# A change to a kernel

A Trainium2 kernel in raw Bass. Each change is traced through the code before it is run; then its result is given, and at the end why.

## The inputs

From the reference program:

~~~python
kernel_name = 'mk_vit_tower_cls_d1_tok_img768_r4_4e0fca'
~~~

The reference program's inputs, by name, type and shape:

~~~text
x: float32 [64, 224, 224, 3]
cls_tok: float32 [1, 1, 192]
L0_tok_W: float32 [192, 768]
L0_tok_b: float32 [192]
L0_tok_cls_token: float32 [1, 1, 192]
L0_tok_pos_embed: float32 [1, 197, 192]
L0_attn_W_attn: float32 [192, 576]
L0_attn_b_attn: float32 [576]
L0_attn_W_proj: float32 [192, 192]
L0_attn_b_proj: float32 [192]
L0_ffn_phi: float32 [64, 16, 192]
L0_ffn_ln_g: float32 [64, 192]
L0_ffn_ln_b: float32 [64, 192]
L0_ffn_w1: float32 [64, 192, 384]
L0_ffn_b1: float32 [64, 384]
L0_ffn_w2: float32 [64, 384, 192]
L0_ffn_b2: float32 [64, 192]
~~~

## The kernel

This version passes the check below. Parts that the changes do not touch are left out, as marked.

~~~python
from contextlib import ExitStack
# ... lines 2 to 7 stand in the diff
def vit_tower(
    nc: bass.Bass,
    x: bass.AP,
    cls_tok: bass.AP,
    W: bass.AP,
    b: bass.AP,
    cls_token: bass.AP,
    pos_embed: bass.AP,
    W_attn: bass.AP,
    b_attn: bass.AP,
    W_proj: bass.AP,
    b_proj: bass.AP,
    phi: bass.AP,
    ln_g: bass.AP,
    ln_b: bass.AP,
    w1: bass.AP,
    b1: bass.AP,
    w2: bass.AP,
    b2: bass.AP,
    out: bass.AP,
):
    B, IMG, _, CH = x.shape
    EMB, PD = W.shape
    PATCH = 16
    SIDE = IMG // PATCH
# ... lines 33 to 38 stand in the diff
    HEADS = 12
    WIN = 6
    HS = EMB // HEADS
    HG = 4
    GROUPS = HEADS // HG
    FC = 96
    NX, NPX, _ = phi.shape
    SLOTS = NX * NPX
    SJ = SLOTS // 128
    HID = w1.shape[2]
    HC = HID // 128
    ROWS = B * NPX
    RJ = ROWS // 128
    KC = PD // 128
    CAUS = 3 * TT
    SCALE = float(HS) ** -0.5
    NEG = -1.0e30
    EPS = 1e-5
    EPS_NORM = 1e-6
    assert TOK == 2 * TT and EMB == 2 * FC and SJ * 16 == 128 and RJ == 8 and B % 2 == 0 and NX % 2 == 0
    ctx = ExitStack()
    with ctx:
        def sb(name, shape, dtype=F32):
            return ctx.enter_context(nc.sbuf_tensor(name, shape, dtype))
        def sbp(phase, name, shape, dtype=F32):
            return phase.enter_context(nc.sbuf_tensor(name, shape, dtype))
        def sem(name):
            return ctx.enter_context(nc.semaphore(name))
        def wait_past(eng, signal, value):
            if not (isinstance(value, int) and value <= 0):
                eng.wait_ge(signal, value)
        ctx.enter_context(nc.allow_non_contiguous_dma(reason="small biases, transposed once"))
        xs_d = nc.dram_tensor("xs_scratch", (NX, B, NPX, EMB), F32, kind="Internal").ap()
        ys_d = nc.dram_tensor("ys_scratch", (NX, B, NPX, EMB), F32, kind="Internal").ap()
        ct_d = nc.dram_tensor("combine_scratch", (B, 128, SJ * TOK), F32, kind="Internal").ap()
        h2_d = nc.dram_tensor("residual_scratch", (B, TT, 2 * EMB), F32, kind="Internal").ap()
        ps = ctx.enter_context(nc.psum_tensor("ps", [128, 8, 512], F32))
        ident = sb("ident", [128, 128])
# ... lines 77 to 83 stand in the diff
        posb = sb("posb", [TT, 2, EMB])
        phiT = sb("phiT", [FC, 2, SJ, 128])
# ... lines 86 to 91 stand in the diff
        phase_a = ExitStack()
        ctx.enter_context(phase_a)
        xin = sbp(phase_a, "xin", [HP, 2, PD])
        xT = sbp(phase_a, "xT", [128, KC, TOK])
        h = sbp(phase_a, "h", [TT, 2, EMB])
        hb = sbp(phase_a, "hb", [TT, 2, EMB])
        st1 = sbp(phase_a, "st1", [TT, 2, 6])
        mv1 = sbp(phase_a, "mv1", [TT, 2, 2])
        ve1 = sbp(phase_a, "ve1", [TT, 2])
# ... lines 101 to 108 stand in the diff
        PT = sbp(phase_a, "PT", [TT, 3, HEADS, TT])
        rden = sbp(phase_a, "rden", [TT, 2, HEADS])
        on = sbp(phase_a, "on", [TT, 2, EMB])
        onT = sbp(phase_a, "onT", [FC, 2, TOK])
        h2 = sbp(phase_a, "h2", [TT, 2, EMB])
        st2 = sbp(phase_a, "st2", [TT, 2, 6])
        mv2 = sbp(phase_a, "mv2", [TT, 2, 2])
        ve2 = sbp(phase_a, "ve2", [TT, 2])
        rs2 = sbp(phase_a, "rs2", [TT, 2])
        xn2 = sbp(phase_a, "xn2", [TT, 2, EMB + 1])
        xn2T = sbp(phase_a, "xn2T", [FC, 2, TOK])
        LT = sbp(phase_a, "LT", [128, SJ, TOK])
        slot_max = sbp(phase_a, "slot_max", [128, SJ])
        tok_part = sbp(phase_a, "tok_part", [128, TOK])
        tok_max = sbp(phase_a, "tok_max", [TT, 2])
        tok_bc = sbp(phase_a, "tok_bc", [128, TOK])
        tok_diag = sbp(phase_a, "tok_diag", [TT, 2, TT])
        Td = sbp(phase_a, "Td", [128, SJ, TOK])
        CT = sbp(phase_a, "CT", [128, SJ, TOK])
        E = sbp(phase_a, "E", [TT, 2, SLOTS])
        rz = sbp(phase_a, "rz", [128, SJ])
        xs = sbp(phase_a, "xs", [128, SJ, EMB])
        DMA_LOADS = sem("setup_loaded")
        wraw = S[0:FC, :, :].rearrange("p a c -> p (a c)")[:, 0:2 * PD].rearrange("p (h f) -> p h f", h=2)
        wre = PT[0:FC, :, :, :].rearrange("p a b c -> p (a b c)")[:, 0:2 * PD].rearrange("p (h f) -> p h f", h=2)
        phin = LT[:, :, :].rearrange("p a c -> p (a c)")[:, 0:SJ * EMB].rearrange("p (j d) -> p j d", j=SJ)
        phisq = Td[:, :, :].rearrange("p a c -> p (a c)")[:, 0:SJ * EMB].rearrange("p (j d) -> p j d", j=SJ)
# ... lines 136 to 141 stand in the diff
        braw = E[0:NX, 0, EMB:2 * EMB]
        b1raw = E[0:NX, 1, 0:HID]
        s_memset = sem("setup_memset")
        s_ident = sem("setup_ident")
        s_maskset = sem("setup_maskset")
        s_reorder = sem("setup_reorder")
        s_phisq = sem("setup_phisq")
        s_par2 = sem("setup_parity2")
        s_par = sem("setup_parity")
        s_phisum = sem("setup_phisum")
        s_phieps = sem("setup_phieps")
        s_phipow = sem("setup_phipow")
        s_newton = sem("setup_newton")
        s_phin = sem("setup_phin")
        s_sT = sem("setup_transposed")
        s_sE = sem("setup_evacuated")
        s_posb = sem("setup_posb")
        N_LOADS = 0
        with nc.Block() as blk:
            loads = [
                (wraw, W.rearrange("(h p) f -> p h f", p=FC)),
                (watt[0:FC, :, :], W_attn.rearrange("(h p) f -> p h f", p=FC)),
                (watt[FC:FC + 1, 0, :], b_attn.unsqueeze(0)),
                (wproj[:, :, :], W_proj.rearrange("(h p) f -> p h f", p=FC)),
                (phin, phi.rearrange("n p d -> (n p) d").rearrange("(q j) d -> q j d", j=SJ)),
                (graw, ln_g), (braw, ln_b), (b1raw, b1),
                (bproj[:, :], b_proj.partition_broadcast(TT)),
                (posb[1:TT, 0, :], pos_embed[0, 0:TT - 1, :]),
                (posb[:, 1, :], pos_embed[0, TT - 1:TOK - 1, :]),
                (posadd[0:1, 0, :], cls_tok[0]),
                (posadd[1:2, 0, :], cls_token[0]),
                (posadd[2:TT, 0, :], b.partition_broadcast(TT - 2)),
                (posadd[:, 1, :], b.partition_broadcast(TT)),
            ]
            N_LOADS = len(loads)
            @blk.sync
            def _(sp):
                sp.wait_ge(s_memset, 1)
                for dst, src in loads:
                    sp.dma_start(dst, src).then_inc(DMA_LOADS, 16)
# ... lines 182 to 204 stand in the diff
                dve.memset(vaug[:, :, HEADS:, :], 0.0)
                dve.memset(xn2[:, :, :], 1.0)
                dve.memset(xn1T[FC:FC + 1, 0, :], 1.0)
# ... lines 208 to 214 stand in the diff
                for hh in range(2):
# ... lines 216 to 228 stand in the diff
                dve.tensor_scalar(phirs, ps[:, 0:4, 0:2 * EMB].rearrange("p k (j d) -> p k j d", j=2),
                                  EPS_NORM, None, ALU.add).then_inc(s_phieps, 1)
                dve.wait_ge(s_phipow, 1)
                dve.reciprocal(phihalf, phihalf).then_inc(s_newton, 1)
                dve.wait_ge(s_newton, 1)
                dve.tensor_tensor(phisq, phihalf, phihalf, ALU.mult).then_inc(s_newton, 1)
                dve.wait_ge(s_newton, 2)
                dve.scalar_tensor_tensor(out=phisq, in0=phisq, scalar=-0.5, in1=phirs, op0=ALU.mult,
                                         op1=ALU.mult).then_inc(s_newton, 1)
                dve.wait_ge(s_newton, 3)
                dve.scalar_tensor_tensor(out=phihalf, in0=phisq, scalar=1.5, in1=phihalf, op0=ALU.add,
                                         op1=ALU.mult).then_inc(s_newton, 1)
                dve.wait_ge(s_newton, 4)
                dve.tensor_tensor(phin, phin, phihalf, ALU.mult).then_inc(s_phin, 1)
                dve.wait_ge(s_sT, 1)
                dve.tensor_copy(WT[:, :, :], ps[:, 4:7, 0:2 * EMB].rearrange("p k (c e) -> p k c e", c=2)
                                ).then_inc(s_sE, 1)
                dve.wait_ge(s_sT, 2)
                dve.tensor_copy(gT[:, :, :], ps[0:FC, 7, 0:2 * NX].rearrange("p (c n) -> p c n", c=2))
                dve.tensor_copy(bT[:, :, :], ps[0:FC, 7, 2 * NX:4 * NX].rearrange("p (c n) -> p c n", c=2))
                dve.tensor_copy(b1T[:, :, :], ps[:, 7, 4 * NX:7 * NX].rearrange("p (c n) -> p c n", c=HC)
                                ).then_inc(s_sE, 1)
                dve.wait_ge(s_sT, 3)
                dve.tensor_copy(phiT[:, :, :, :], ps[0:FC, 0:4, :].rearrange("p k n -> p (k n)")
                                ).then_inc(s_sE, 1)
            @blk.scalar
            def _(act):
                act.wait_ge(s_phieps, 1)
                act.activation(phihalf, phirs, ACT.Sqrt).then_inc(s_phipow, 1)
            @blk.tensor
# ... lines 259 to 265 stand in the diff
                                          wre[:, hh, k * 128:(k + 1) * 128], ident[0:FC, 0:FC])
                mm.then_inc(s_sT, 1)
                for n, (src, parts, width) in enumerate(
                        [(graw[:, 0:FC], FC, 0), (graw[:, FC:], FC, 0), (braw[:, 0:FC], FC, 0), (braw[:, FC:], FC, 0)]
                        + [(b1raw[:, c * 128:(c + 1) * 128], 128, 0) for c in range(HC)]):
                    mm = pe.transpose(ps[0:parts, 7, n * NX:(n + 1) * NX], src, ident[0:NX, 0:NX])
                mm.then_inc(s_sT, 1)
                pe.wait_ge(s_par, 1)
                pe.wait_ge(s_phisq, 1)
                for k in range(4):
                    mm = pe.matmul(ps[:, k, 0:2 * EMB], parity, phisq[:, 2 * k:2 * k + 2, :],
                                   start=True, stop=True)
                mm.then_inc(s_phisum, 1)
                pe.wait_ge(s_phin, 1)
                pe.wait_ge(s_phieps, 1)
                for hh in range(2):
                    for j in range(SJ):
                        k = hh * SJ + j
                        mm = pe.transpose(ps[0:FC, k // 4, (k % 4) * 128:(k % 4 + 1) * 128],
                                          phin[:, j, hh * FC:(hh + 1) * FC], ident[:, :])
                mm.then_inc(s_sT, 1)
        x_loaded = sem("x_loaded")
        xT_ready = sem("xT_ready")
        xT_copied = sem("xT_copied")
        Z_ready = sem("Z_ready")
        h_ready = sem("h_ready")
        hb_ready = sem("hb_ready")
        st1_ready = sem("st1_ready")
        mv1_ready = sem("mv1_ready")
        ve1_ready = sem("ve1_ready")
        rs1_ready = sem("rs1_ready")
        xn1_ready = sem("xn1_ready")
# ... lines 298 to 306 stand in the diff
        S_masked = sem("S_masked")
        mx_ready = sem("mx_ready")
        S_shifted = sem("S_shifted")
        P_ready = sem("P_ready")
        PT_ready = sem("PT_ready")
        PT_copied = sem("PT_copied")
        O_ready = sem("O_ready")
        rden_ready = sem("rden_ready")
        on_ready = sem("on_ready")
        onT_ready = sem("onT_ready")
        onT_copied = sem("onT_copied")
        proj_ready = sem("proj_ready")
        h2_ready = sem("h2_ready")
        h2_stored = sem("h2_stored")
        st2_ready = sem("st2_ready")
        mv2_ready = sem("mv2_ready")
        ve2_ready = sem("ve2_ready")
        rs2_ready = sem("rs2_ready")
        xn2_ready = sem("xn2_ready")
        xn2T_ready = sem("xn2T_ready")
        xn2T_copied = sem("xn2T_copied")
        LT_ready = sem("LT_ready")
        LT_copied = sem("LT_copied")
        smax_ready = sem("smax_ready")
        tpart_ready = sem("tpart_ready")
        tpartT_ready = sem("tpartT_ready")
        tmax_ready = sem("tmax_ready")
        tdiag_ready = sem("tdiag_ready")
        tbc_ready = sem("tbc_ready")
        tbc_copied = sem("tbc_copied")
        U_ready = sem("U_ready")
        CT_ready = sem("CT_ready")
        CT_stored = sem("CT_stored")
        Td_ready = sem("Td_ready")
        TdT_ready = sem("TdT_ready")
        E_ready = sem("E_ready")
        Xs_ready = sem("Xs_ready")
        rz_ready = sem("rz_ready")
        xs_ready = sem("xs_ready")
# ... lines 346 to 354 stand in the diff
                pe.wait_ge(x_loaded, (i + 1) * (16 * SIDE))
                wait_past(pe, E_ready, i - 1)
                for k in range(KC):
                    for t in range(2):
                        mm = pe.transpose(ps[:, 3 + k // 2, (k % 2) * NPATCH + t * HP:(k % 2) * NPATCH + (t + 1) * HP],
                                          xin[:, t, k * 128:(k + 1) * 128], ident[0:HP, 0:HP])
                mm.then_inc(xT_ready, 1)
            @staticmethod
            def embed(pe, i):
                pe.wait_ge(xT_copied, i + 1)
                for t in range(2):
                    for k in range(KC):
                        mm = pe.matmul(ps[0:TT, 4, t * EMB:(t + 1) * EMB], xT[:, k, t * TT:(t + 1) * TT],
                                       WT[:, k, :], start=(k == 0), stop=(k == KC - 1))
                mm.then_inc(Z_ready, 1)
            @staticmethod
            def turn(pe, i, src, bank, ready, done):
                pe.wait_ge(ready, i + 1)
                for t in range(2):
                    for c in range(2):
                        mm = pe.transpose(ps[0:FC, bank, c * TOK + t * TT:c * TOK + (t + 1) * TT],
                                          src[:, t, c * FC:(c + 1) * FC], ident[0:TT, 0:TT])
                mm.then_inc(done, 1)
            @staticmethod
            def qk(pe, i, j):
                if j == 0:
                    pe.wait_ge(xn1T_copied, i + 1)
# ... lines 382 to 388 stand in the diff
            @staticmethod
            def v(pe, i):
                wait_past(pe, h2_ready, i)
                for t in range(2):
                    for c in range(2):
                        n = FC + 1 - c
                        mm = pe.matmul(ps[0:TT, 0, t * EMB:(t + 1) * EMB], xn1T[0:n, c, t * TT:(t + 1) * TT],
                                       watt[0:n, c, 2 * EMB:3 * EMB], start=(c == 0), stop=(c == 1))
                mm.then_inc(v_ready, 1)
# ... lines 398 to 413 stand in the diff
                pe.wait_ge(P_ready, i * GROUPS + j + 1)
                if j == 0:
                    pe.wait_ge(S_masked, (i + 1) * GROUPS * 2)
                elif j == 1:
                    pe.wait_ge(h_ready, embedded)
                else:
                    pe.wait_ge(PT_copied, i * GROUPS + j - 1)
                for c in range(3):
                    for g in range(HG):
                        mm = pe.transpose(ps[0:TT, 3 * (j % 2) + c, g * TT:(g + 1) * TT],
                                          S[:, HG * j + g, c * TT:(c + 1) * TT], ident[0:TT, 0:TT])
                mm.then_inc(PT_ready, 1)
            @staticmethod
            def weigh(pe, i, part):
                pe.wait_ge(PT_copied, i * GROUPS + 2 + part)
                W1 = HS + 1
                for n in (range(2 * HG), range(2 * HG, HEADS))[part]:
                    for t in range(2):
                        o = ps[0:TT, 3 + t, n * W1:(n + WIN) * W1]
                        for kt in range(t + 1):
                            mm = pe.matmul(o, PT[:, t + kt, n, :], vaug[:, kt, n:n + WIN, :],
                                           start=(kt == 0), stop=(kt == t))
                if part == 1:
                    mm.then_inc(O_ready, 1)
            @staticmethod
            def proj(pe, i):
                pe.wait_ge(onT_copied, i + 1)
                for t in range(2):
                    for c in range(2):
                        mm = pe.matmul(ps[0:TT, 0, t * EMB:(t + 1) * EMB], onT[:, c, t * TT:(t + 1) * TT],
                                       wproj[:, c, :], start=(c == 0), stop=(c == 1))
                mm.then_inc(proj_ready, 1)
        class act_att:
            @staticmethod
            def patches(act, i):
                act.wait_ge(xT_ready, i + 1)
                wait_past(act, Z_ready, i)
                for k in range(3):
                    cp = act.activation(xT[:, 2 * k:2 * k + 2, 2:TOK], seg(3 + k, NPATCH), ACT.Copy)
                cp.then_inc(xT_copied, 1)
            @staticmethod
            def turn(act, i, dst, bank, ready, done, free=None):
                act.wait_ge(ready, i + 1)
                if free is not None:
                    wait_past(act, free, i)
                act.activation(dst[0:FC, :, :], ps[0:FC, bank, 0:2 * TOK].rearrange("p (c t) -> p c t", c=2),
                               ACT.Copy).then_inc(done, 1)
            @staticmethod
# ... lines 462 to 471 stand in the diff
                s = S[:, HG * j:HG * (j + 1), :]
                act.activation(s, s, ACT.Exp).then_inc(P_ready, 1)
            @staticmethod
            def probs_turn(act, i, j):
                act.wait_ge(PT_ready, i * GROUPS + j + 1)
                if j == 0:
                    wait_past(act, O_ready, i)
                act.activation(PT[:, :, HG * j:HG * (j + 1), :].rearrange("p c g t -> p c (g t)"),
                               ps[0:TT, 3 * (j % 2):3 * (j % 2) + 3, 0:HG * TT],
                               ACT.Copy).then_inc(PT_copied, 1)
        def layernorm_stats(dve, i, src, st, mv, src_ready, st_ready, mv_ready):
            dve.wait_ge(src_ready, i + 1)
            for t in range(2):
                s_ = dve.bn_stats(st[:, t, :], src[:, t, :])
            s_.then_inc(st_ready, 1)
            dve.wait_ge(st_ready, i + 1)
            dve.memset(spare[:, :], 0.0)
            for t in range(2):
                s_ = dve.bn_aggr(mv[:, t, :], st[:, t, :])
            s_.then_inc(mv_ready, 1)
        class dve_att:
            @staticmethod
            def embed(dve, i):
                dve.wait_ge(Z_ready, i + 1)
                wait_past(dve, hb_ready, i)
                dve.tensor_tensor(h[:, :, :], ps[0:TT, 4, 0:2 * EMB].rearrange("p (t e) -> p t e", t=2),
                                  posb[:, :, :], ALU.add).then_inc(h_ready, 1)
                layernorm_stats(dve, i, h, st1, mv1, h_ready, st1_ready, mv1_ready)
            @staticmethod
            def norm1(dve, i):
                dve.wait_ge(rs1_ready, i + 1)
                wait_past(dve, xn1T_ready, i)
                for t in range(2):
                    s_ = dve.tensor_scalar(xn1[:, t, :], h[:, t, :], mv1[:, t, 0:1], rs1[:, t:t + 1],
                                           ALU.subtract, ALU.mult)
# ... lines 507 to 517 stand in the diff
                                ps[0:TT, 0, 0:2 * EMB].rearrange("p (t n r) -> p t n r", t=2, r=HS)
                                ).then_inc(v_copied, 1)
            @staticmethod
            def softmax(dve, i, j):
                n = i * GROUPS + j + 1
                s = S[:, HG * j:HG * (j + 1), :]
# ... lines 524 to 530 stand in the diff
                                         in0=ps[0:TT, 1:3, :].rearrange("p b (g t) -> p (b g) t", g=2)[:, :, 0:TOK],
                                         scalar=SCALE, in1=mask[:, TT:].unsqueeze(1).broadcast_to([TT, HG, TOK]),
                                         op0=ALU.mult, op1=ALU.add).then_inc(S_masked, 1)
                dve.wait_ge(S_masked, 2 * n)
                for t in range(2):
                    m = dve.tensor_reduce(mx[:, t, HG * j:HG * (j + 1)], s[:, :, t * TT:(2 * t + 1) * TT], AX.X,
                                          ALU.max)
                m.then_inc(mx_ready, 1)
                dve.wait_ge(mx_ready, n)
                for t in range(2):
                    w = (t + 1) * TT
                    sh = dve.tensor_tensor(s[:, :, t * TT:t * TT + w], s[:, :, t * TT:t * TT + w],
                                           mx[:, t, HG * j:HG * (j + 1)].unsqueeze(2).broadcast_to([TT, HG, w]),
                                           ALU.subtract)
                sh.then_inc(S_shifted, 1)
            @staticmethod
            def weigh(dve, i):
                dve.wait_ge(O_ready, i + 1)
                o = ps[0:TT, 3:5, 0:HEADS * (HS + 1)].rearrange("p t (n r) -> p t n r", n=HEADS)
                dve.reciprocal(rden[:, :, :], o[:, :, :, HS]).then_inc(rden_ready, 1)
                dve.wait_ge(rden_ready, i + 1)
                wait_past(dve, onT_ready, i)
                for t in range(2):
                    m = dve.tensor_tensor(on[:, t, :].rearrange("p (n r) -> p n r", r=HS), o[:, t, :, 0:HS],
                                          rden[:, t, :].unsqueeze(2).broadcast_to([TT, HEADS, HS]), ALU.mult)
                m.then_inc(on_ready, 1)
            @staticmethod
            def resid(dve, i):
                dve.wait_ge(proj_ready, i + 1)
                dve.wait_ge(hb_ready, i + 1)
                wait_past(dve, h2_stored, i * 16)
                dve.tensor_tensor(h2[:, :, :], ps[0:TT, 0, 0:2 * EMB].rearrange("p (t e) -> p t e", t=2),
                                  hb[:, :, :], ALU.add).then_inc(h2_ready, 1)
                layernorm_stats(dve, i, h2, st2, mv2, h2_ready, st2_ready, mv2_ready)
            @staticmethod
            def norm2(dve, i):
                dve.wait_ge(rs2_ready, i + 1)
                wait_past(dve, Xs_ready, i * 4)
                for t in range(2):
                    s_ = dve.tensor_scalar(xn2[:, t, 0:EMB], h2[:, t, :], mv2[:, t, 0:1], rs2[:, t:t + 1],
                                           ALU.subtract, ALU.mult)
                s_.then_inc(xn2_ready, 1)
        def pool_rstd(pool, i, mv, ve, rs, mv_ready, ve_ready, rs_ready, reader):
            pool.wait_ge(mv_ready, i + 1)
            pool.tensor_tensor(ve[:, :], mv[:, :, 1], eps_ln[0:TT, 0:2], ALU.add).then_inc(ve_ready, 1)
            pool.wait_ge(ve_ready, i + 1)
            wait_past(pool, reader, i)
            pool.tensor_tensor(rs[:, :], ve[:, :], minus_half[0:TT, 0:2], ALU.pow).then_inc(rs_ready, 1)
        class pe_moe:
            @staticmethod
            def logits(pe, i, k):
                if k == 0:
                    pe.wait_ge(xn2T_copied, i + 1)
                if k == 2:
                    wait_past(pe, xs_ready, i * 4)
                for j in (2 * k, 2 * k + 1):
                    for c in range(2):
                        mm = pe.matmul(ps[:, 4 + k, (j % 2) * TOK:(j % 2 + 1) * TOK], phiT[:, c, j, :],
                                       xn2T[:, c, :], start=(c == 0), stop=(c == 1))
                mm.then_inc(LT_ready, 1)
            @staticmethod
            def tokmax_turn(pe, i):
                pe.wait_ge(tpart_ready, i + 1)
                for t in range(2):
                    mm = pe.transpose(ps[0:TT, 5, t * 128:(t + 1) * 128], tok_part[:, t * TT:(t + 1) * TT],
                                      ident[:, :])
                mm.then_inc(tpartT_ready, 1)
            @staticmethod
            def tokmax_spread(pe, i):
                pe.wait_ge(tdiag_ready, i + 1)
                for t in range(2):
                    mm = pe.matmul(ps[:, 5, 256 + t * TT:256 + (t + 1) * TT], ones[:, :], tok_diag[:, t, :],
                                   start=True, stop=True)
                mm.then_inc(tbc_ready, 1)
            @staticmethod
            def shifted_turn(pe, i):
                pe.wait_ge(Td_ready, 2 * (i + 1))
                pe.wait_ge(LT_copied, (i + 1) * 4)
                for t in range(2):
                    for j in range(SJ):
                        mm = pe.transpose(ps[0:TT, 4 + 2 * t + j // 4, (j % 4) * 128:(j % 4 + 1) * 128],
                                          Td[:, j, t * TT:(t + 1) * TT], ident[:, :])
# ... lines 613 to 625 left out
        class act_moe:
            @staticmethod
            def logits(act, i, k):
# ... lines 629 to 632 left out
                act.activation(LT[:, 2 * k:2 * k + 2, :], seg(4 + k), ACT.Copy).then_inc(LT_copied, 1)
            @staticmethod
            def spread(act, i):
                act.wait_ge(tbc_ready, i + 1)
                wait_past(act, U_ready, i)
                act.activation(tok_bc[:, :], ps[:, 5, 256:256 + TOK], ACT.Copy).then_inc(tbc_copied, 1)
# ... lines 639 to 648 left out
        class dve_moe:
            @staticmethod
            def slotmax(dve, i, half):
                js = slice(half * SJ // 2, (half + 1) * SJ // 2)
                dve.wait_ge(LT_copied, i * 4 + 2 * (half + 1))
                dve.tensor_reduce(slot_max[:, js], LT[:, js, :], AX.X, ALU.max).then_inc(smax_ready, 1)
            @staticmethod
            def shift(dve, i, half):
# ... lines 657 to 659 left out
                dve.tensor_tensor(Td[:, js, :], LT[:, js, :],
                                  slot_max[:, js].unsqueeze(2).broadcast_to([128, SJ // 2, TOK]),
                                  ALU.subtract).then_inc(Td_ready, 1)
            @staticmethod
            def tokpart(dve, i):
                wait_past(dve, tpartT_ready, i)
                dve.tensor_reduce(tok_part[:, :], LT[:, :, :].rearrange("p j t -> p t j"), AX.X,
                                  ALU.max).then_inc(tpart_ready, 1)
            @staticmethod
            def tokmax(dve, i):
                dve.wait_ge(tpartT_ready, i + 1)
                dve.tensor_reduce(tok_max[:, :], ps[0:TT, 5, 0:256].rearrange("p (t n) -> p t n", t=2), AX.X,
                                  ALU.max).then_inc(tmax_ready, 1)
                dve.wait_ge(tmax_ready, i + 1)
                for t in range(2):
                    d = dve.tensor_scalar(tok_diag[:, t, :], ident[0:TT, 0:TT], tok_max[:, t:t + 1], None,
                                          ALU.mult)
                d.then_inc(tdiag_ready, 1)
            @staticmethod
            def dispatch(dve, i, k):
# ... lines 680 to 682 left out
                dve.reciprocal(rz[:, 2 * k:2 * k + 2], o[:, :, EMB]).then_inc(rz_ready, 1)
# ... lines 684 to 686 left out
                dve.tensor_tensor(xs[:, 2 * k:2 * k + 2, :], o[:, :, 0:EMB],
                                  rz[:, 2 * k:2 * k + 2].unsqueeze(2).broadcast_to([128, 2, EMB]),
                                  ALU.mult).then_inc(xs_ready, 1)
        def load_x(sp, i):
            for r in range(SIDE):
# ... lines 692 to 694 left out
                dst = xin[p0:p0 + SIDE, r // HI, :].rearrange("p (a f) -> p a f", a=PATCH)
                sp.dma_start(dst, src).then_inc(x_loaded, 16)
# ... lines 697 to 699 left out
        ACT_ORDER = ["m.dturn", "a.s0", "e.patches", "a.s1", "a.s2", "a.p0", "a.p1", "a.p2",
                     "m.spread", "e.turn1", "a.turno", "m.combine", "a.turn2", "e.qk", "l.0", "l.1", "l.2", "l.3"]
        DVE_ORDER = ["m.slot0", "m.shift0", "m.slot1", "m.shift1", "a.s0", "a.s1", "a.s2", "e.embed", "m.x0", "m.x1",
                     "e.norm1", "m.tokpart", "m.tokmax", "a.weigh", "m.x2", "m.x3", "a.proj", "a.turn2", "e.kv"]
        def run_pe(pe, i, parts):
            for s in PE_ORDER:
                if s[0] not in parts:
# ... lines 707 to 713 left out
                elif s in ("e.q0", "e.q1", "e.q2"):
                    pe_att.qk(pe, i + 1, int(s[3]))
# ... lines 716 to 719 left out
                elif s in ("a.p0", "a.p1", "a.p2"):
                    pe_att.probs_turn(pe, i, int(s[3]), i + 2 if "e" in parts else B)
# ... lines 722 to 740 left out
        def run_act(act, i, parts):
            for s in ACT_ORDER:
                if s[0] not in parts:
# ... lines 744 to 749 left out
                elif s == "e.qk":
                    act_att.qk(act, i + 1)
# ... lines 752 to 769 left out
        def run_dve(dve, i, parts):
            for s in DVE_ORDER:
                if s[0] not in parts:
# ... lines 773 to 797 left out
        def pool_combine(pool, i):
# ... lines 799 to 801 left out
            pool.tensor_tensor(CT[:, :, :], LT[:, :, :],
                               tok_bc[:, :].unsqueeze(1).broadcast_to([128, SJ, TOK]),
                               ALU.subtract).then_inc(U_ready, 1)
        def run_pool(pool, i, parts):
            if "e" in parts:
                pool_rstd(pool, i + 1, mv1, ve1, rs1, mv1_ready, ve1_ready, rs1_ready, xn1_ready)
            if "m" in parts:
                pool_combine(pool, i - 1)
            if "a" in parts:
                pool_rstd(pool, i, mv2, ve2, rs2, mv2_ready, ve2_ready, rs2_ready, xn2_ready)
            if "e" in parts:
                wait_past(pool, h2_ready, i + 1)
                pool.tensor_tensor(hb[:, :, :], h[:, :, :],
                                   bproj[:, :].unsqueeze(1).broadcast_to([TT, 2, EMB]),
                                   ALU.add).then_inc(hb_ready, 1)
        def run_sp(sp, i, parts, load=True):
# ... lines 818 to 820 left out
            if "m" in parts:
# ... lines 822 to 826 left out
            if "a" in parts:
# ... lines 828 to 864 left out
        phase_a.close()
# ... lines 866 to 916 left out
        def expert_pre_dve(dve, n, u, k):
# ... lines 918 to 932 left out
            for t in range(RJ):
                s_ = dve.tensor_scalar(ehn[:, t, :], ein[u][:, t, :], emv[:, t, 0:1], ers[:, t:t + 1],
                                       ALU.subtract, ALU.mult)
            s_.then_inc(ehn_ready, 1)
        def expert_pre_pe(pe, n):
            pe.wait_ge(ehn_ready, n + 1)
            wait_past(pe, ehT_copied, n * 4)
            for c in range(2):
                for hh in range(2):
                    for t in range(4):
                        mm = pe.transpose(ps[0:FC, 2 * c + hh, t * 128:(t + 1) * 128],
                                          ehn[:, 4 * hh + t, c * FC:(c + 1) * FC], ident[:, :])
                    mm.then_inc(ehT_ready, 1)
        def expert_pre_act(act, n, u):
            act.wait_ge(col_ready, n + 1)
            wait_past(act, H_ready, n * NH)
            for c in range(2):
                for hh in range(2):
                    act.wait_ge(ehT_ready, n * 4 + 2 * c + hh + 1)
                    act.activation(ehT[:, c, hh * 512:(hh + 1) * 512], ps[0:FC, 2 * c + hh, :], ACT.Identity,
# ... lines 953 to 985 left out
        def expert_dve(dve, n, u):
            wait_past(dve, ys_stored, n * 16)
            for m in range(4):
                dve.wait_ge(Y_ready, n * 4 + m + 1)
                dve.tensor_tensor(ys[:, 2 * m:2 * m + 2, :],
                                  ps[:, 6 + m % 2, 0:2 * EMB].rearrange("p (t e) -> p t e", t=2),
                                  eb2[u][:, :].unsqueeze(1).broadcast_to([128, 2, EMB]),
                                  ALU.add).then_inc(Y_copied, 1)
        with nc.Block() as blk:
# ... lines 995 to 1053 left out
            def _(pool):
                with pool.Fori(0, NX) as n:
                    pool.wait_ge(emv_ready, n + 1)
                    pool.tensor_tensor(eve[:, :], emv[:, :, 1], eps_ln[:, :], ALU.add).then_inc(eve_ready, 1)
# ... lines 1058 to 1062 left out
        cct = [sb(f"cct{u}", [128, SJ, TOK]) for u in range(NB)]
        cys = [sb(f"cys{u}", [128, SJ, YW]) for u in range(NB)]
        ch2 = [sb(f"ch2_{u}", [TT, 2, EMB]) for u in range(NB)]
        cout = [sb(f"cout{u}", [TT, 2, EMB]) for u in range(NB)]
        crd = [sb(f"crd{u}", [TT, 2]) for u in range(NB)]
# ... lines 1068 to 1090 left out
        def comb_dve(dve, i, u, k):
# ... lines 1092 to 1097 left out
            for t in range(2):
                o = dve.scalar_tensor_tensor(out=cout[u][:, t, :], in0=ps[0:TT, u, t * YW:t * YW + EMB],
                                             scalar=crd[u][:, t:t + 1], in1=ch2[u][:, t, :],
                                             op0=ALU.mult, op1=ALU.add)
# ... lines 1102 to 1140 left out
def kernel(**inputs):
# ... lines 1142 to 1151 left out
    for i, (shape, dtype) in enumerate(_OUTS):
# ... lines 1153 to 1158 left out
~~~

## The check

Each version is built for the chip and then run in the instruction-level simulator with its race detector on. The run must end, and the outputs must be finite and agree with the reference within bounds. A version can fail by a data race, a semaphore race, a deadlock, NaN or inf, wrong values, a read of memory that it has not written, or a refusal by the build. The simulator fills memory that was never written with NaN and refuses most reads of bytes that still belong to an earlier tile. The race detector takes semaphore waits and drains, with what follows from them, as order. Queue order serves between TensorE's matmuls and transposes, except in the row-tile case below; on another engine it does not order a compute instruction's write after an earlier compute instruction's read, whatever the distance. It also counts as data races, when nothing orders them, two engines on one PSUM bank and 32-partition quadrant, reads included; two matmuls from different row tiles of one tiling mode into one bank and quadrant; and two Pool instructions in which different Q7 cores both read or both write the same 16 partitions, the cores being counted from each operand's start partition. A wait on an engine's compute instruction covers its earlier compute instructions. Most reads of SBUF or PSUM bytes last written under another tensor's name are refused, padding included.

## Change 1, to the kernel above

~~~diff
--- before.py
+++ after.py
@@ -2,6 +2,7 @@
 import concourse.bass as bass
 from concourse import mybir
 F32 = mybir.dt.float32
+F32R = mybir.dt.float32r
 ALU = mybir.AluOpType
 ACT = mybir.ActivationFunctionType
 AX = mybir.AxisListType
@@ -33,6 +34,7 @@
     NPATCH = SIDE * SIDE
     TOK = NPATCH + 2
     TT = TOK // 2
+    TE = TT + TT % 2
     HP = NPATCH // 2
     HI = SIDE // 2
     PX = PATCH * CH
@@ -77,7 +79,7 @@
         ones = sb("ones", [TT, 128])
         mask = sb("mask", [TT, CAUS])
         WT = sb("WT", [128, KC, EMB])
-        wqk = sb("wqk", [FC + 1, 2, 2, GROUPS, HG, 32])
+        wqk = sb("wqk", [FC + 1, 2, 2, HEADS, 2 * HS])
         watt = sb("watt", [FC + 1, 2, 3 * EMB])
         wproj = sb("wproj", [FC, 2, EMB])
         bproj = sb("bproj", [TT, EMB])
@@ -86,6 +88,7 @@
         minus_half = sb("minus_half", [128, RJ])
         eps_ln = sb("eps_ln", [128, RJ])
         spare = sb("spare", [128, 1])
+        minus_rest = sb("minus_rest", [128, 1])
         gT = sb("gT", [FC, 2, NX])
         bT = sb("bT", [FC, 2, NX])
         b1T = sb("b1T", [128, HC, NX])
@@ -101,8 +104,10 @@
         rs1 = sbp(phase_a, "rs1", [TT, 2])
         xn1 = sbp(phase_a, "xn1", [TT, 2, EMB])
         xn1T = sbp(phase_a, "xn1T", [FC + 1, 2, TOK])
-        qT = sbp(phase_a, "qT", [128, GROUPS, TOK])
-        kT = sbp(phase_a, "kT", [128, GROUPS, HG, TOK])
+        q_high = sbp(phase_a, "q_high", [128, GROUPS, TOK], F32R)
+        qT = sbp(phase_a, "qT", [128, GROUPS, TOK], F32R)
+        k_high = sbp(phase_a, "k_high", [128, GROUPS, HG, TOK], F32R)
+        k_rest = sbp(phase_a, "k_rest", [128, GROUPS, HG, TOK], F32R)
         vaug = sbp(phase_a, "vaug", [TT, 2, HEADS + WIN - 1, HS + 1])
         S = sbp(phase_a, "S", [TT, HEADS, CAUS])
         mx = sbp(phase_a, "mx", [TT, 2, HEADS])
@@ -136,6 +141,7 @@
         phirs = CT[:, :, :].rearrange("p a c -> p (a c)")[:, 0:SJ * EMB].rearrange("p (j d) -> p j d", j=SJ)
         phihalf = xs[:, :, :]
         parity2 = rz[:, 0:2]
+        row_rest = rz[:, 2:3]
         parity = tok_part[:, 0:128]
         posadd = xn1[:, :, :]
         graw = E[0:NX, 0, 0:EMB]
@@ -182,23 +188,23 @@
             @blk.gpsimd
             def _(pool):
                 pool.memset(posb[:, :, :], 0.0).then_inc(s_memset, 1)
-                pool.memset(kT[:, :, :, :], 0.0).then_inc(s_memset, 1)
+                pool.memset(k_high[:, :, :, :].bitcast(F32), 0.0).then_inc(s_memset, 1)
+                pool.memset(k_rest[:, :, :, :].bitcast(F32), 0.0).then_inc(s_memset, 1)
                 pool.memset(ident[:, :], 0.0).then_inc(s_memset, 1)
-                pool.wait_ge(s_memset, 3)
+                pool.wait_ge(s_memset, 4)
                 pool.affine_select(out=ident[:, :], in_=ident[:, :], compare_op=ALU.not_equal, fill=1.0,
                                    base=0, pattern=[[-1, 128]], channel_multiplier=1).then_inc(s_ident, 1)
                 pool.memset(ones[:, :], 1.0).then_inc(s_memset, 1)
                 pool.memset(minus_half[:, :], -0.5).then_inc(s_memset, 1)
                 pool.memset(eps_ln[:, :], EPS).then_inc(s_memset, 1)
                 pool.memset(mask[:, :], 0.0).then_inc(s_memset, 1)
-                pool.wait_ge(s_memset, 7)
+                pool.wait_ge(s_memset, 8)
                 for c in (0, 2):
                     m = mask[:, c * TT:(c + 1) * TT]
                     pool.affine_select(out=m, in_=m, compare_op=ALU.is_ge, fill=NEG, base=0,
                                        pattern=[[-1, TT]], channel_multiplier=1).then_inc(s_maskset, 1)
             @blk.vector
             def _(dve):
-                dve.memset(wqk[:, :, :, :, :, :], 0.0).then_inc(s_reorder, 1)
                 for k in range(KC):
                     dve.memset(xT[:, k, 0:2], 0.0)
                 dve.memset(vaug[:, :, 0:HEADS, :], 1.0)
@@ -208,7 +214,10 @@
                 dve.wait_ge(s_ident, 1)
                 dve.tensor_reduce(parity2, ident[:, :].rearrange("p (a c) -> p c a", c=2), AX.X,
                                   ALU.add).then_inc(s_par2, 1)
-                dve.wait_ge(s_par2, 1)
+                dve.tensor_reduce(row_rest, ident[:, :].rearrange("p (s u r) -> p s u r", s=4, u=2)[:, :, 1, :],
+                                  AX.XY, ALU.add).then_inc(s_par2, 1)
+                dve.wait_ge(s_par2, 2)
+                dve.tensor_scalar(minus_rest[:, :], row_rest, -1.0, None, ALU.mult)
                 dve.tensor_copy(parity.rearrange("p (a c) -> p a c", c=2),
                                 parity2.unsqueeze(1).broadcast_to([128, 64, 2])).then_inc(s_par, 1)
                 dve.wait_ge(DMA_LOADS, 16 * N_LOADS)
@@ -216,13 +225,14 @@
                     dve.tensor_copy(wre[:, hh, :].rearrange("p (a b c) -> p a b c", a=PATCH, b=PATCH),
                                     wraw[:, hh, :].rearrange("p (c a b) -> p a b c", a=PATCH, b=PATCH)
                                     ).then_inc(s_reorder, 1)
-                dve.wait_ge(s_reorder, 1)
                 for hh in range(2):
                     for qk in range(2):
-                        parts = FC + 1 - hh
-                        dve.tensor_copy(wqk[0:parts, hh, qk, :, :, 0:HS],
-                                        watt[0:parts, hh, qk * EMB:(qk + 1) * EMB].rearrange(
-                                            "p (j g r) -> p j g r", j=GROUPS, g=HG)).then_inc(s_reorder, 1)
+                        for u in range(2):
+                            parts = FC + 1 - hh
+                            dve.tensor_scalar(wqk[0:parts, hh, qk, :, u * HS:(u + 1) * HS],
+                                              watt[0:parts, hh, qk * EMB:(qk + 1) * EMB].rearrange(
+                                                  "p (n r) -> p n r", r=HS),
+                                              -1.0 if (qk, u) == (0, 1) else 1.0, None, ALU.mult)
                 dve.tensor_tensor(posb[:, :, :], posb[:, :, :], posadd, ALU.add).then_inc(s_posb, 1)
                 dve.tensor_tensor(phisq, phin, phin, ALU.mult).then_inc(s_phisq, 1)
                 dve.wait_ge(s_phisum, 1)
@@ -259,7 +269,7 @@
             def _(pe):
                 pe.wait_ge(DMA_LOADS, 16 * N_LOADS)
                 pe.wait_ge(s_ident, 1)
-                pe.wait_ge(s_reorder, 3)
+                pe.wait_ge(s_reorder, 2)
                 for k in range(KC):
                     for hh in range(2):
                         mm = pe.transpose(ps[:, 4 + k // 2, (k % 2) * EMB + hh * FC:(k % 2) * EMB + (hh + 1) * FC],
@@ -298,9 +308,10 @@
         xn1T_ready = sem("xn1T_ready")
         xn1T_copied = sem("xn1T_copied")
         qk_ready = sem("qk_ready")
-        q_copied = sem("q_copied")
-        kact_copied = sem("kact_copied")
-        kdve_copied = sem("kdve_copied")
+        q_high_ready = sem("q_high_ready")
+        q_split = sem("q_split")
+        k_high_ready = sem("k_high_ready")
+        k_split = sem("k_split")
         v_ready = sem("v_ready")
         v_copied = sem("v_copied")
         S_ready = sem("S_ready")
@@ -346,9 +357,8 @@
         xs_stored = sem("xs_stored")
         def seg(bank, width=TOK):
             return ps[:, bank, 0:2 * width].rearrange("p (c t) -> p c t", c=2)
-        def copy_keys(copy, g, *how):
-            return copy(kT[32 * g:32 * (g + 1), :, g, :],
-                        ps[32 * g:32 * (g + 1), 1:1 + GROUPS, TOK:2 * TOK], *how)
+        def head_keys(dst, g):
+            return dst[32 * g:32 * (g + 1), :, g, :]
         class pe_att:
             @staticmethod
             def patches(pe, i):
@@ -382,7 +392,7 @@
                 for qk in range(2):
                     for c in range(2):
                         n = FC + 1 - c
-                        mm = pe.matmul(ps[:, 1 + j, qk * TOK:(qk + 1) * TOK], wqk[0:n, c, qk, j, :, :],
+                        mm = pe.matmul(ps[:, 1 + j, qk * TOK:(qk + 1) * TOK], wqk[0:n, c, qk, HG * j:HG * (j + 1), :],
                                        xn1T[0:n, c, :], start=(c == 0), stop=(c == 1))
                 if j == GROUPS - 1:
                     mm.then_inc(qk_ready, 1)
@@ -398,16 +408,18 @@
             @staticmethod
             def scores(pe, i, j):
                 if j == 0:
-                    pe.wait_ge(q_copied, i + 1)
-                    pe.wait_ge(kact_copied, i + 1)
-                    pe.wait_ge(kdve_copied, i + 1)
+                    pe.wait_ge(q_split, i + 1)
+                    pe.wait_ge(k_split, i + 1)
                     pe.wait_ge(v_copied, i + 1)
                 else:
                     pe.wait_ge(S_masked, (i * GROUPS + j) * 2)
-                pe.matmul(ps[0:TT, 0, 0:HG * TT], qT[:, j, 0:TT], kT[:, j, :, 0:TT], start=True, stop=True)
-                for g in range(0, HG, 2):
-                    mm = pe.matmul(ps[0:TT, 1 + g // 2, :].rearrange("p (g t) -> p g t", g=2)[:, :, 0:TOK],
-                                   qT[:, j, TT:TOK], kT[:, j, g:g + 2, :], start=True, stop=True)
+                for k, keys in enumerate((k_high, k_rest)):
+                    pe.matmul(ps[0:TT, 0, 0:HG * TE], qT[:, j, 0:TT], keys[:, j, :, 0:TE],
+                              start=(k == 0), stop=(k == 1))
+                for k, keys in enumerate((k_high, k_rest)):
+                    for g in range(0, HG, 2):
+                        mm = pe.matmul(ps[0:TT, 1 + g // 2, :].rearrange("p (g t) -> p g t", g=2)[:, :, 0:TOK],
+                                       qT[:, j, TT:TOK], keys[:, j, g:g + 2, :], start=(k == 0), stop=(k == 1))
                 mm.then_inc(S_ready, 1)
             @staticmethod
             def probs_turn(pe, i, j, embedded):
@@ -462,10 +474,10 @@
             def qk(act, i):
                 act.wait_ge(qk_ready, i + 1)
                 wait_past(act, S_ready, i * GROUPS)
-                act.activation(qT[:, :, :], ps[:, 1:1 + GROUPS, 0:TOK], ACT.Copy).then_inc(q_copied, 1)
-                for g in range(2):
-                    cp = copy_keys(act.activation, g, ACT.Copy)
-                cp.then_inc(kact_copied, 1)
+                act.activation(q_high[:, :, :], ps[:, 1:1 + GROUPS, 0:TOK], ACT.Copy).then_inc(q_high_ready, 1)
+                for g in range(HG):
+                    act.activation(head_keys(k_high, g), ps[32 * g:32 * (g + 1), 1:1 + GROUPS, TOK:2 * TOK],
+                                   ACT.Copy).then_inc(k_high_ready, 1)
             @staticmethod
             def probs(act, i, j):
                 act.wait_ge(S_shifted, i * GROUPS + j + 1)
@@ -507,11 +519,17 @@
                 s_.then_inc(xn1_ready, 1)
             @staticmethod
             def kv(dve, i):
-                dve.wait_ge(q_copied, i + 1)
                 wait_past(dve, S_ready, i * GROUPS)
-                for g in range(2, HG):
-                    cp = copy_keys(dve.tensor_copy, g)
-                cp.then_inc(kdve_copied, 1)
+                dve.wait_ge(q_high_ready, i + 1)
+                dve.scalar_tensor_tensor(out=qT[:, :, :], in0=ps[:, 1:1 + GROUPS, 0:TOK],
+                                         scalar=minus_rest[:, 0:1], in1=q_high[:, :, :],
+                                         op0=ALU.mult, op1=ALU.add).then_inc(q_split, 1)
+                for g in range(HG):
+                    dve.wait_ge(k_high_ready, i * HG + g + 1)
+                    sp_ = dve.tensor_tensor(head_keys(k_rest, g),
+                                            ps[32 * g:32 * (g + 1), 1:1 + GROUPS, TOK:2 * TOK],
+                                            head_keys(k_high, g), ALU.subtract)
+                sp_.then_inc(k_split, 1)
                 dve.wait_ge(v_ready, i + 1)
                 wait_past(dve, O_ready, i)
                 dve.tensor_copy(vaug[:, :, 0:HEADS, 0:HS],
@@ -524,7 +542,7 @@
                 dve.wait_ge(S_ready, n)
                 wait_past(dve, PT_ready, i * GROUPS)
                 dve.scalar_tensor_tensor(out=s[:, :, 0:TT],
-                                         in0=ps[0:TT, 0, 0:HG * TT].rearrange("p (g t) -> p g t", g=HG),
+                                         in0=ps[0:TT, 0, 0:HG * TE].rearrange("p (g t) -> p g t", g=HG)[:, :, 0:TT],
                                          scalar=SCALE, in1=mask[:, 0:TT].unsqueeze(1).broadcast_to([TT, HG, TT]),
                                          op0=ALU.mult, op1=ALU.add).then_inc(S_masked, 1)
                 dve.scalar_tensor_tensor(out=s[:, :, TT:],
~~~

### Trace

1. The diff in order.
 - `F32R`, and `TE = TT + TT % 2`.
 - `wqk` reshaped to `[FC+1,2,2,HEADS,2*HS]`; new `minus_rest` [128,1].
 - `qT` becomes F32R; new `q_high`, `k_high`, `k_rest`; `kT` is gone.
 - `row_rest = rz[:, 2:3]`.
 - Pool memsets go from three to four before `ident`, and the waits become 4 and 8.
 - DVE setup: `wqk` memset removed, `row_rest` reduce and `minus_rest` added, `wqk` filled by eight `tensor_scalar`; PE's `s_reorder` wait goes from 3 to 2.
 - Semaphores `q_copied`, `kact_copied`, `kdve_copied` become `q_high_ready`, `q_split`, `k_high_ready`, `k_split`.
 - `copy_keys` becomes `head_keys`; `qk` and `scores` matmuls are re-indexed; scores take two passes.
 - ACT `qk` and DVE `kv` rewritten on PSUM banks 1 to 3; the softmax read of bank 0 uses stride `TE`.

2. Shapes. EMB = 192, HS = 16, HEADS = 12, GROUPS = 3. SIDE is 14, giving NPATCH 196, TOK 198, TT 99, TE 100. `HG * TE` = 400 columns, inside a 512-column bank. `keys[:, j, :, 0:TE]` takes columns 0 to 99 of 198, all inside a head's row. Column 99 of each output block is unused: softmax slices `[:, :, 0:TT]`.

3. Setup semaphores. `s_memset`: posb 1, k_high 2, k_rest 3, ident 4, then `wait_ge(s_memset, 4)`; ones 5, minus_half 6, eps 7, mask 8, then wait 8. The counts agree. `s_reorder` now gets one increment per `hh` from `wre`, so 2, matching PE's wait of 2. `s_par2` gets two increments and the wait is 2, before both readers of `rz[:, 0:3]`. All agree.

4. Does removing the `wqk` memset leave unwritten bytes? For hh 0, 97 rows are written; for hh 1, 96. Per qk, all 12 heads get columns 0:16 and 16:32. PE reads `wqk[0:n, c, qk, HG*j:HG*(j+1), :]` with n = 97 and 96, so every byte it reads is written. `watt[FC:FC+1,0,:]` is loaded from `b_attn`, and the wait on `DMA_LOADS` stands before. `minus_rest` and `wqk` are read only after the block ends.

5. Is the arithmetic the same? Q rows 32g+0..15 hold q and 32g+16..31 hold -q; k rows hold k twice. `row_rest` sums identity columns with u = 1, so it is 1 where p % 32 >= 16. `qT = ps * minus_rest + q_high`: first half q_high, second half q - rounded q. `k_rest = ps - k_high`. The product over both halves with `k_high` plus `k_rest` is (qh+qr)(kh+kr), q times k. Off-diagonal key blocks are zero from the memsets. No NaN arises, since a finite value times -0 adds nothing.

6. Accumulation flags. Bank 0: k = 0 start, k = 1 add over the same columns. Bank 1: `k_high` for g = 0, then bank 2 for g = 2, then `k_rest` for each without start. One group per bank, so no `first_mm` clears another group's bits. This closes.

7. Reuse across images. ACT writes `q_high` and `k_high` for image i after `wait_past(act, S_ready, i * GROUPS)`. `S_ready` at that value follows scores of image i-1, which wait `q_split` and `k_split` at i, so DVE's reads of the old data are done. DVE waits on the same `S_ready` before writing `qT` and `k_rest`. For i = 0 nothing is earlier. These SBUF hazards close.

8. Do ACT and DVE meet on PSUM? ACT `qk` runs:
 `act.activation(q_high[:, :, :], ps[:, 1:1 + GROUPS, 0:TOK], ACT.Copy).then_inc(q_high_ready, 1)`, then for g in 0..3 an activation reading `ps[32*g:32*(g+1), 1:1+GROUPS, TOK:2*TOK]`. No wait stands between them.
 DVE `kv` runs `dve.wait_ge(q_high_ready, i + 1)` and then reads `in0=ps[:, 1:1 + GROUPS, 0:TOK]` on all 128 partitions.
 For i = 0: when `q_high_ready` reaches 1, DVE may start its read of banks 1, 2, 3, quadrants 0 to 3. ACT at that moment begins g = 0, reading banks 1, 2, 3, quadrant 0, then quadrants 1, 2, 3. The columns differ (0:198 against 198:396), but the Trainium skill states that collisions go by bank and 32-partition quadrant, with ScalarE read against VectorE read included and disjoint columns no excuse.

9. Could another wait order the pair? DVE's first wait on `k_high_ready` (`i * HG + g + 1`) comes after the `scalar_tensor_tensor`, too late for it. `S_ready` at `i * GROUPS` concerns image i-1. ACT waits on `q_split` nowhere in `qk`. The sole link is `q_high_ready`, which precedes both sides. In the old code the same overlap was split: ACT took quadrants 0 and 1, DVE 2 and 3, and `q_copied` held DVE until the full-width read ended. In the new code the full-width read belongs to DVE as well, and nothing covers it. The pair is unordered for every image.

10. The later `k_rest` loop is sound: DVE on quadrant g waits for ACT's g, while ACT can only be on a higher quadrant.

11. Legality. `scalar_tensor_tensor` and `tensor_tensor` each have one PSUM tensor and one SBUF tensor. All operands of `head_keys` start at 32g. Moving counts 400 and 396 are even. The F32 bitcast memset writes zeros under the same tensor name. The Trainium skill does not say more on float32r matmul inputs; no printed line shows a refusal. Growth is about 12 KiB per partition on a sum near 145 KiB, well inside 208.

12. Weighing. Setup, arithmetic and reuse hold. The one fault is step 8: ACT's key reads and DVE's q read on banks 1 to 3 in the same quadrants with nothing between, present on the first image. A build refusal is the smaller alternative. The forecast is a reported data race through a PSUM bank conflict.

Verdict before the run: it fails with a data race (chance of passing: 5 in 100).

### Result

The version failed with a data race.

~~~text
PsumBankConflict: PSUM bank conflict (core 0): DVE READ(ps) and the earlier Activation READ(ps) both use PSUM bank 1, partitions 0-31, and nothing orders them: the earlier instruction is Activation instruction #7 and engine DVE is only synchronized with Activation instructions through #6.
Prior Instruction I-1369 : ACT Activation out=[dt.float32r@k_high_set:[[2376, 32], [792, 3], [1, 198]]] in=[dt.float32@ps_set+710:[[4096, 32], [512, 3], [1, 198]], 0, 1, 0] func=ActivationFunctionType.Copy  update:S[k_high_ready]++1
Current Instruction I-1609 : DVE TensorScalarPtr wait:S[q_high_ready]>=1 out=[dt.float32r@qT_set:[[594, 128], [1, 594]]] in=[dt.float32@ps_set+512:[[4096, 128], [512, 3], [1, 198]], dt.float32@minus_rest_set:[[1, 128], [1, 1]], dt.float32r@q_high_set:[[594, 128], [1, 594]]] op0=AluOpType.mult reverse0=False op1=AluOpType.add reverse1=False apply_transpose=False is_tensor_scalar_addr=False is_scalar_tensor_tensor=True is_tensor_tensor_scan=False negate_second_output=False  update:S[q_split]++1
~~~

## Trying a fix

Steps 8 and 9 found this fault: I-1369 is the g = 0 key copy on quadrant 0, I-1609 the full-width q split, synchronized only through Activation #6, the `q_high` copy. A repair must order the split after all four key copies; a wait in `kv` does that.

~~~diff
--- before.py
+++ after.py
@@ -522,4 +522,5 @@
                 wait_past(dve, S_ready, i * GROUPS)
                 dve.wait_ge(q_high_ready, i + 1)
+                dve.wait_ge(k_high_ready, (i + 1) * HG)
                 dve.scalar_tensor_tensor(out=qT[:, :, :], in0=ps[:, 1:1 + GROUPS, 0:TOK],
                                          scalar=minus_rest[:, 0:1], in1=q_high[:, :, :],
~~~

Each image raises `k_high_ready` by HG = 4, so the new count is reached exactly when the last key copy ends, and every DVE read of banks 1 to 3 follows the ACT reads. ACT waits for nothing from this `kv`, so no cycle arises. The waits in the loop become redundant. No memory is added. What remains is a later fault that this early stop hid, such as the precision of the split or an unprinted wait. Chance of passing: 88 in 100.

The patched version passed the check.

The pass confirms that one wait for all four key copies orders the q split after them; the patched version was not run on a chip. It cures the fault but orders more than needed: the `k_rest` subtraction of quadrant g no longer overlaps ACT's copies of higher quadrants, and the waits in the loop are redundant. Splitting q after the loop would keep that overlap. The try's "must" is too strong: holding ACT's key copies until `q_split` is raised, or splitting q one quadrant at a time after that quadrant's key copy, would also order the pair. No other printed line shows the same slip.

## Why change 1 failed

The rule that decides, from the Trainium skill's PSUM page: two engines on one bank and 32-partition quadrant need an order, reads and disjoint columns included. Before the change, ACT copied key quadrants 0 and 1 and DVE 2 and 3, after `q_copied`. A run on a chip could be harmed: the page measures overlapping ScalarE and VectorE reads raising `PSUM_COLLISION` and returning wrong data. This kernel on a chip: not run.

The trace in hindsight. The forecast of the trace was right, and by the reported cause: steps 8 and 9 decided it. Step 11's "about 12 KiB" holds: with TOK 198 (the strides in the message), `q_high` adds 2376 bytes and the second key buffer 9504, which is 11880, and `wqk` stays at 6144 bytes (2·2·3·4·32·4 and 2·2·12·32·4), so about 11.6 KiB. Its "sum near 145 KiB" fits only with that growth already in: the allocations printed up to `xs`, the small NX buffers aside, come to about 142 KiB after the change and about 130 KiB before it. Either is well inside 208. The pass of the patched version settles the float32r build doubt of step 11.

To carry over. When a change makes one engine read or write PSUM after a semaphore raised by the first of several PSUM accesses on another engine, check the remaining accesses for shared bank and 32-partition quadrant, whatever their columns.
